# A change to a kernel

A Trainium2 kernel in Tile. Each change is traced through the code before it is run; then its result is given, and at the end why.

## The inputs

The reference program's inputs, by name, type and shape:

~~~text
x: float32 [4, 32, 128, 128]
L0_conv_norm1_w: float32 [1]
L0_conv_norm1_b: float32 [1]
L0_conv_Kcw: float32 [1, 32, 32, 17, 2]
L0_conv_Ksw: float32 [32, 1]
L0_conv_Qcw: float32 [1, 32, 32, 17, 2]
L0_conv_Qsw: float32 [32, 1]
L0_conv_Vcw: float32 [1, 32, 32, 17, 2]
L0_conv_Vsw: float32 [32, 1]
L0_conv_Pcw: float32 [32, 1, 64, 33, 2]
L0_conv_Psw: float32 [1, 32]
L0_conv_attn_w: float32 [1]
L0_conv_attn_b: float32 [1]
L0_conv_norm2_w: float32 [1]
L0_conv_norm2_b: float32 [1]
L0_conv_m0cw: float32 [1, 1, 64, 33, 2]
L0_conv_m0sw: float32 [1, 1]
L0_conv_m1cw: float32 [1, 1, 64, 33, 2]
L0_conv_m1sw: float32 [1, 1]
L0_conv_mon_w: float32 [1]
L0_conv_mon_b: float32 [1]
L1_attn_W1: float32 [256, 16]
L1_attn_b1: float32 [16]
L1_attn_w2: float32 [16, 1]
L1_attn_b2: float32 [1]
L1_ffn_router_w: float32 [128, 8]
L1_ffn_router_b: float32 [8]
L1_ffn_expert_w: float32 [8, 128, 128]
L1_ffn_expert_b: float32 [8, 128]
~~~

## The kernel

This version passes the check below. Parts that the changes do not touch are left out, as marked.

~~~python
import numpy as np
import concourse.bass as bass
import concourse.tile as tile
from concourse import mybir
from concourse.masks import make_identity
F32 = mybir.dt.float32
AF = mybir.ActivationFunctionType
ALU = mybir.AluOpType
AX = mybir.AxisListType
PSUM = bass.MemoryType.PSUM
P = 128
B, T, H, C = 4, 32, 128, 128
NH = 32
KX, KY = 64, 33
KA = 17
GI = 8
NPIX = H * C
# ... lines 18 to 20 left out
NE = 8
IC = 1024
NB = IC // P
# ... lines 24 to 28 left out
def _constants():
    w = np.arange(P)
    kx = np.concatenate([np.arange(32), np.arange(-32, 0)])
    ky = np.arange(KY)
    th = 2 * np.pi / P
    c, s = np.cos(th * np.outer(w, kx)), np.sin(th * np.outer(w, kx))
    rows = np.concatenate([c, -s, -c], 1)
# ... lines 36 to 47 stand in the diff
    comb = np.zeros((4, 32, 3, 32))
    comb[0, :, 0], comb[3, :, 0] = eye, -eye
    comb[1, :, 1], comb[2, :, 1] = eye, eye
    comb[:, :, 2] = -comb[:, :, 0]
    halves = np.concatenate([np.eye(64), np.eye(64)], 0)
# ... lines 53 to 64 stand in the diff
    groups = []
    a = 0
    for m in GROUP_SIZES:
        s = np.zeros((A + 1, 2**m), np.float32)
        for n in range(2**m):
            for i in range(m):
                s[a + i, n] = -1.0 if n >> i & 1 else 1.0
        groups.append(s)
        a += m
    groups[0][A] = 1.0
    return np.concatenate(groups, 1)
def _inv_std(nc, small, out, var, eps, nhalf):
    n = out.shape[1]
    ve = small.tile([P, n], F32, name="ve", tag=f"ve{n}")
# ... lines 79 to 85 stand in the diff
    pools.append(tc.tile_pool(name="l0_x", bufs=2))
    const, ps, images = (p.__enter__() for p in pools)
    def load(b):
        xt = images.tile([P, T, C], F32, name=f"x_{b}", tag="x")
        for g in range(0, T, GI):
            eng = nc.sync if g % 16 == 0 else nc.scalar
            eng.dma_start(out=xt[:, g : g + GI], in_=x[b, g : g + GI].rearrange("t w c -> w t c"))
        return xt
# ... lines 94 to 101 stand in the diff
        return cst[:, at[0] - n : at[0]]
# ... lines 103 to 109 stand in the diff
    ident = const.tile([P, P], F32, name="ident")
    make_identity(nc, ident)
    mean_w = const.tile([P, P], F32, name="mean_w")
    nc.vector.memset(mean_w, 0.5 / P)
    one_of_8 = const.tile([P, 39], F32, name="one_of_8")
    nc.vector.memset(one_of_8, 0.0)
# ... lines 116 to 154 stand in the diff
    gb = const.tile([P, 2, 2, NM], F32, name="gb")
    hs = const.tile([NH, 4], F32, name="hs")
    nc.scalar.dma_start(out=hs, in_=heads)
    ks, qs, vs, psw = (hs[:, i : i + 1] for i in range(4))
    pv = const.tile([2 * NH, 1], F32, name="pv")
    nc.scalar.dma_start(out=pv[:NH], in_=heads[:, 2:3])
    nc.scalar.dma_start(out=pv[NH:], in_=heads[:, 2:3])
    psw2 = const.tile([2 * NH, 1], F32, name="psw2")
    nc.scalar.dma_start(out=psw2[:NH], in_=heads[:, 3:4])
    nc.scalar.dma_start(out=psw2[NH:], in_=heads[:, 3:4])
    nc.vector.tensor_mul(pv, pv, psw2)
    work = [
        tc.tile_pool(name="l0_grp", bufs=2),
        tc.tile_pool(name="l0_small", bufs=1),
        tc.tile_pool(name="l0_modes", bufs=1),
    ]
    grp, small, modes = (p.__enter__() for p in work)
    pools += work
    flip = [0]
    def evacuate(out, in_):
        flip[0] = (flip[0] + 1) % 3
        if flip[0]:
            nc.scalar.copy(out, in_)
        else:
            nc.vector.tensor_copy(out, in_)
    def per_image(name):
        return small.tile([P, T], F32, name=name, tag=name)
    def scalars(op, name, a, b):
        out = per_image(name)
        if isinstance(b, float) or b.shape[1] == 1:
# ... lines 185 to 198 left out
    def stats(name, st):
        pk = small.tile([P, 2, T], F32, name="pk", tag="pk")
        sq = small.tile([P, T, 2], F32, name="pk_sq", tag="pk_sq")
        nc.vector.tensor_tensor(pk[:, 0], st[:, :, 1], st[:, :, 4], ALU.add)
        nc.vector.tensor_tensor(pk[:, 1], st[:, :, 2], st[:, :, 5], ALU.add)
        nc.vector.tensor_mul(sq, st[:, :, 1::3], st[:, :, 1::3])
        nc.vector.scalar_tensor_tensor(
            pk[:, 1], pk[:, 1], 1.0 / 64, sq[:, :, 0], ALU.mult, ALU.add
        )
        nc.vector.tensor_tensor(pk[:, 1], pk[:, 1], sq[:, :, 1], ALU.add)
        m = ps.tile([P, 2, T], F32, name="m", tag="wide")
        nc.tensor.matmul(m, mean_w, pk, start=True, stop=True)
        mean, var = per_image(f"{name}_mean"), per_image(f"{name}_var")
        nc.vector.tensor_copy(mean, m[:, 0])
        nc.vector.tensor_mul(var, mean, mean)
        nc.vector.tensor_tensor(var, m[:, 1], var, ALU.subtract)
        return mean, var
    def forward(images, c1, c2, take, change=None):
        n = c1.shape[1]
        z = grp.tile([P, GI, 192], F32, name="z", tag="z")
        for k in range(0, GI, 2):
            pz = ps.tile([P, 2, 192], F32, name="pz", tag="a")
            for j in range(2):
                nc.tensor.matmul(pz[:, j], images[k + j], rows, start=True, stop=True)
            evacuate(z[:, k : k + 2], pz)
        if change is not None:
            change(z)
        for k in range(0, GI, 4):
            px = ps.tile([P, 4, n], F32, name="px", tag="b")
            for j in range(4):
# ... lines 229 to 234 stand in the diff
            for j in range(4):
                nc.tensor.matmul(pv2[:, j], spec[:, k + j], inv, start=True, stop=True)
            v = grp.tile([2 * KY, 4, P], F32, name="v", tag="v", bufs=3)
            evacuate(v, pv2)
            four = ps.tile([P, 4, C], F32, name="four", tag="b")
            for j in range(4):
                nc.tensor.matmul(four[:, j], v[:, j], icol, start=True, stop=True)
            take(k, four)
# ... lines 243 to 245 left out
    GROUPS = range(0, T, GI)
    def sums(name, matrix, src):
        m = ps.tile(list(src.shape), F32, name=name, tag="wide")
        nc.tensor.matmul(m, matrix, src, start=True, stop=True)
        return m
    def one(name, n=1):
        return small.tile([P, n], F32, name=name, tag=name)
    def image_sums(b, xt):
        rows8 = ps.tile([64, 4, C], F32, name="rows8", tag="wide")
        for g in GROUPS:
            xx2 = grp.tile([P, GI, C], F32, name="xx2", tag="pr", bufs=6)
            nc.scalar.activation(xx2, xt[:, g : g + GI], AF.Square)
            for h in range(2):
                m = g // 4 + h
                for k, src in enumerate((xt[:, 4 * m : 4 * m + 4], xx2[:, 4 * h : 4 * h + 4])):
                    nc.tensor.matmul(
                        rows8[32 * k : 32 * k + 32],
                        one_of_8[:, 7 - m : 39 - m],
                        src,
# ... lines 265 to 267 left out
        ev = grp.tile([64, 4, C], F32, name="ev", tag="v", bufs=3)
        nc.scalar.copy(ev, rows8)
        s12 = ps.tile([P, 2, 512], F32, name="s12", tag="wide")[:, :, :T]
        for j in range(4):
            for k in range(2):
                r = slice(32 * k, 32 * k + 8)
                nc.tensor.matmul(s12[:, k, j::4], ev[r, j], ident[r, r], start=True, stop=True)
        sv = small.tile([P, 2, T], F32, name="sv", tag="pk_sq")
        nc.vector.tensor_copy(sv, s12)
        tot = one("tot", 2)
        nc.vector.tensor_reduce(tot, sv, AX.X, ALU.add)
        mg = sums("mg", group, tot)
# ... lines 280 to 283 left out
        nc.vector.tensor_tensor(gv, mg[:, 1:2], gv, ALU.subtract)
        gr, _ = inv_std("gn_r", gv, 1)
        gs = one("gs")
        nc.vector.tensor_mul(gs, gm, gr)
        both = small.tile([P, 2, 32], F32, name="both", tag="both")
        nc.vector.tensor_scalar(both[:, 0], of_group, gr, None, ALU.mult)
        nc.vector.tensor_scalar(both[:, 1], of_group, gs, -1.0, ALU.mult, ALU.mult)
        by_group = small.tile([P, 2, 32], F32, name="by_group", tag="by_group")
# ... lines 292 to 299 stand in the diff
        nc.vector.tensor_scalar(gs128, gs, 128.0, None, ALU.mult)
        gg = one("gg")
        nc.vector.tensor_mul(gg, gs, gs128)
        gr2 = one("gr2")
        nc.vector.tensor_mul(gr2, gr, gr)
        grs = one("grs")
        nc.vector.tensor_scalar(grs, gs, gr, -2.0, ALU.mult, ALU.mult)
        y12 = small.tile([P, 2, T], F32, name="y12", tag="pk")
        nc.vector.tensor_scalar(y12[:, 0], sv[:, 0], gr, gs128, ALU.mult, ALU.subtract)
# ... lines 309 to 312 left out
        nc.vector.tensor_scalar(y12, y12, 1.0 / NPIX, None, ALU.mult)
        my = sums("my", ones, y12)
        ym, yv = per_image("ym"), per_image("yv")
        nc.vector.tensor_copy(ym, my[:, 0])
        nc.vector.tensor_mul(yv, ym, ym)
        nc.vector.tensor_tensor(yv, my[:, 1], yv, ALU.subtract)
        yr, _ = inv_std("n1_r", yv)
        ysc = scalars(ALU.mult, "n1_s", yr, par[:, N1W : N1W + 1])
        return by_group, colg, m128, ysc
    normed = image_sums(0, loaded)
    prep_pool = tc.tile_pool(name="l0_prep", bufs=1)
    prep = prep_pool.__enter__()
    def padded(src, name, tag):
        raw = prep.tile([NH, 32, KA, 2], F32, name=f"{name}_raw", tag="raw", bufs=2)
        nc.sync.dma_start(out=raw, in_=src)
        out = []
        for ri in range(2):
            t = prep.tile([NH, KX, KA], F32, name=f"{name}_{ri}", tag=f"{tag}_{ri}")
            nc.gpsimd.memset(t, 0.0)
            nc.vector.tensor_copy(t[:, 0:16, :], raw[:, 0:16, :, ri])
            nc.vector.tensor_copy(t[:, 48:64, :], raw[:, 16:32, :, ri])
            c0 = prep.tile([NH, KX], F32, name=f"{name}_c0_{ri}", tag=f"c0_{ri}")
            nc.vector.tensor_copy(c0, t[:, :, 0])
            op = ALU.add if ri == 0 else ALU.subtract
            nc.vector.tensor_tensor(t[:, 1:, 0], c0[:, 1:], c0[:, :0:-1], op)
            nc.vector.tensor_scalar(t[:, 1:, 0], t[:, 1:, 0], 0.5, None, ALU.mult)
            if ri == 1:
                nc.vector.memset(t[:, 0:1, 0], 0.0)
            out.append(t)
        return out
    k_re, k_im = padded(kcw, "k", "k")
    q_re, q_im = padded(qcw, "q", "q")
    nc.vector.tensor_scalar(k_re, k_re, ks, None, ALU.add)
    nc.vector.tensor_scalar(q_re, q_re, qs, None, ALU.add)
    t1 = prep.tile([NH, KX, KA], F32, name="t1")
    t2 = prep.tile([NH, KX, KA], F32, name="t2")
    wd = prep.tile([NH, KA, 2, KX], F32, name="wd", tag="wd")
    for part, (a, b, c, d, op) in enumerate(
        (
            (q_re, k_re, q_im, k_im, ALU.add),
            (q_im, k_re, q_re, k_im, ALU.subtract),
        )
    ):
# ... lines 356 to 358 left out
        for half in range(2):
            view = wd[:, :, half, :].rearrange("n y x -> n x y")
            nc.vector.tensor_scalar(view, t1, 128.0, None, ALU.mult)
        nc.vector.tensor_scalar(wd[:, 0], wd[:, 0], 0.5, None, ALU.mult)
        dst = (w_re, w_im)[part]
        for y0 in range(0, KA, 16):
            n = min(16, KA - y0)
            pt = ps.tile([P, 16, NH], F32, name="pt", tag="a")
# ... lines 367 to 373 left out
    nc.vector.memset(w_re[96:97, 0], 0.0)
# ... lines 375 to 380 left out
    pq = ps.tile([NH, NH], F32, name="pq", tag="a")
    nc.tensor.matmul(pq, ones_n, qkd, start=True, stop=True)
    nc.vector.tensor_copy(qk, pq)
    def spectra_of_images(b, xt, normed):
        _, colg, m128, ysc = normed
        n = 1 + 2 * KY
        xx = modes.tile([P, T, n], F32, name=f"xx_{b}", tag="xx")
        for g in GROUPS:
            def scaled(k, px):
                i = slice(g + k, g + k + 4)
                nc.vector.tensor_tensor(
                    xx[:, i], px, ysc[:, i].unsqueeze(2).to_broadcast([P, 4, n]), ALU.mult
                )
            def less_mean(z):
                nc.vector.tensor_scalar(z[:, :, 0], z[:, :, 0], m128, None, ALU.subtract)
                nc.vector.tensor_scalar(z[:, :, P], z[:, :, P], m128, None, ALU.add)
            forward([xt[:, g + t] for t in range(GI)], colg[:, 0], colg[:, 1], scaled, less_mean)
        nc.vector.tensor_copy(xx[0:1, :, 1 + KY], par[0:1, N1B : N1B + 1].to_broadcast([1, T]))
        nc.vector.tensor_copy(xx[64:65, :, 1], par[64:65, N1B : N1B + 1].to_broadcast([1, T]))
        nc.vector.tensor_copy(xx[32:33, :, 0], xx[32:33, :, 1 + KY + 32])
        nc.vector.memset(xx[96:97, :, 0], 0.0)
        xd = dram.tile([T, 2, KX, KY], F32, name=f"xd_{b}")
        for part in range(2):
            nc.sync.dma_start(
                out=xd[:, part].rearrange("t x y -> x t y"),
                in_=xx[64 * part : 64 * part + 64, :, 1 + KY :],
            )
        xm = modes.tile([P, 2 * KA, T], F32, name=f"xm_{b}", tag="xm")
        for k, y0 in enumerate((1 + KY, 1)):
# ... lines 410 to 413 left out
    def value_weights():
        v_re, v_im = padded(vcw, "v", "k")
        pw = prep.tile([NH, KX, KY, 2], F32, name="pw")
        nc.sync.dma_start(out=pw, in_=pcw)
        p1 = prep.tile([NH, KX, KA], F32, name="p1", tag="q_0")
        nc.vector.tensor_scalar(p1, pw[:, :, :KA, 0], psw, None, ALU.add)
        gd = dram.tile([2, NH, NM], F32, name="gd")
        for ri, (b, d, op) in enumerate(
            ((v_re, v_im, ALU.subtract), (v_im, v_re, ALU.add))
        ):
            g = prep.tile([NH, KX, KY], F32, name=f"g{ri}", tag="wd")
            nc.scalar.activation(g, pw[:, :, :, ri], AF.Copy, scale=vs)
# ... lines 426 to 429 left out
            nc.sync.dma_start(out=gd[ri], in_=g.rearrange("n x y -> n (x y)"))
            for k in range(2):
                nc.sync.dma_start(
                    out=gb[:, k, ri],
                    in_=gd[ri, 16 * k : 16 * k + 16].unsqueeze(0).to_broadcast([8, 16, NM]),
                )
    def attention_weights(b, front):
        xx, xm, _ = front
        xs = per_image("xs")
        nc.vector.tensor_copy(xs, xx[:, :, 0])
        xp = ps.tile([P, KA, T], F32, name="xp", tag="wide")
# ... lines 441 to 443 left out
        so = ps.tile([T, T], F32, name="so", tag="wide")
        xh = per_image("xh")
        nc.vector.tensor_scalar(xh, xs, 0.5, None, ALU.mult)
        for yy in range(KA, 32):
            nc.tensor.matmul(so, xx[:, :, 1 + KY + yy], xx[:, :, 1 + KY + yy], start=yy == KA, stop=False)
        nc.tensor.matmul(so, xh, xs, start=False, stop=True)
        sod = grp.tile([T, T, T], F32, name="sod", tag="pr", bufs=6)
        nc.vector.tensor_tensor(
            sod,
            ident[:T, :T].unsqueeze(2).to_broadcast([T, T, T]),
            so.unsqueeze(1).to_broadcast([T, T, T]),
            ALU.mult,
        )
        sp = ps.tile([P, T, 16], F32, name="sp", tag="b")
        for yy in range(KA):
            xs_p = xp[:, yy].unsqueeze(2).to_broadcast(tt)
            xs_s = xm[:, yy].unsqueeze(2).to_broadcast(tt)
            pa = grp.tile(tt, F32, name="pa", tag="pr", bufs=6)
            pb = grp.tile(tt, F32, name="pb", tag="pr", bufs=6)
            for k, t in enumerate((pa, pb)):
                other = xm[:, k * KA + yy].unsqueeze(1).to_broadcast(tt)
# ... lines 465 to 468 left out
            for j, (wt, pp, h) in enumerate(
                (w, p, h) for w, p in ((w_re, pa), (w_im, pb)) for h in range(2)
# ... lines 471 to 478 left out
        spt = grp.tile([P, T, 16], F32, name="spt", tag="v", bufs=3)
        nc.scalar.copy(spt, sp)
        nn = [2 * NH, T, 16]
        sc = ps.tile(nn, F32, name="sc", tag="wide")
        for h in range(2):
# ... lines 484 to 490 left out
            nc.tensor.matmul(
                sc[32 * h : 32 * h + 32],
                halves[:, 32 * h : 32 * h + 32],
# ... lines 494 to 497 left out
        ph = grp.tile(nn, F32, name="ph", tag="pr", bufs=6)
        mx = small.tile([2 * NH, 16], F32, name="mx", tag="mx")
        nc.vector.tensor_reduce(mx, sc.rearrange("n s t -> n t s"), AX.X, ALU.max)
        nc.vector.tensor_tensor(ph, sc, mx.unsqueeze(1).to_broadcast(nn), ALU.subtract)
        nc.scalar.activation(ph, ph, AF.Exp)
        sm = small.tile([2 * NH, 16], F32, name="sm", tag="mx")
        nc.vector.tensor_reduce(sm, ph.rearrange("n s t -> n t s"), AX.X, ALU.add)
        nc.vector.reciprocal(sm, sm)
        nc.vector.tensor_tensor(ph, ph, sm.unsqueeze(1).to_broadcast(nn), ALU.mult)
        prd = dram.tile([2, T, 16, T], F32, name=f"prd_{b}")
        pr = big.tile([P, 4, 2, T], F32, name=f"pr_{b}", tag="prob")
# ... lines 509 to 514 left out
                    in_=ph[p0 : p0 + 16],
                )
            eng = nc.scalar if k else nc.sync
            eng.dma_start(
                out=pr[:, :, k], in_=prd[k].rearrange("(i s) n t -> (s n) i t", i=4)
            )
        return ph, pr
# ... lines 522 to 528 stand in the diff
    for b in range(B):
        xt = loaded
        by_group, _, _, ysc = normed
        xd = front[2]
        if b + 1 < B:
            loaded = load(b + 1)
        ph, pr = weights
        cp = per_image("cp")
        sel = scalars(ALU.mult, "sel", same, ysc)
        for h in range(2):
            r = slice(32 * h, 32 * h + 32)
            cm = ps.tile([P, T, 16], F32, name="cm", tag="a")
            nc.tensor.matmul(cm, pv[r].to_broadcast([NH, P]), ph[r], start=True, stop=True)
            cd = grp.tile([P, T, 16], F32, name="cd", tag="v", bufs=3)
            nc.vector.tensor_tensor(cd, cm, sel.unsqueeze(2).to_broadcast([P, T, 16]), ALU.mult)
            nc.vector.tensor_reduce(
                cp[:, 16 * h : 16 * h + 16], cd.rearrange("p s t -> p t s"), AX.X, ALU.add
            )
        nc.vector.tensor_add(cp, cp, same)
        bd = small.tile([P, 4, T], F32, name="bd", tag="bd")
        nc.vector.tensor_tensor(
            bd,
            block.unsqueeze(2).to_broadcast([P, 4, T]),
            cp.unsqueeze(1).to_broadcast([P, 4, T]),
            ALU.mult,
        )
        q = big.tile([P, T, C], F32, name=f"q_{b}", tag="q")
        def skips(c0):
            px = ps.tile([P, 4, P], F32, name="pxt", tag="a")
            for k in range(4):
                for j in range(4):
                    nc.tensor.matmul(
                        px[32 * j : 32 * j + 32, k],
# ... lines 562 to 566 left out
            xq = grp.tile([P, 4, P], F32, name="xq", tag="v", bufs=3)
            for k in range(4):
                g = c0 // 4 + k
                nc.scalar.activation(
                    xq[:, k],
                    px[:, k],
                    AF.Identity,
                    bias=by_group[:, 1, g : g + 1],
                    scale=by_group[:, 0, g : g + 1],
                )
            sk = ps.tile([P, 16, T], F32, name="sk", tag="b")
            for k in range(4):
                nc.tensor.matmul(
# ... lines 580 to 586 stand in the diff
            m = nk * KY
            po = ps.tile([P, NK * KY], F32, name="po", tag="a")[:, :m]
            for i in range(4):
                xb = late.tile([P, 2, NK * KY], F32, name="xb", tag="xb")[:, :, :m]
                for r in range(2):
                    nc.sync.dma_start(
                        out=xb[:, r],
                        in_=xd[8 * i : 8 * i + 8, r, x0 : x0 + nk]
                        .rearrange("s x y -> s (x y)")
                        .unsqueeze(1)
                        .to_broadcast([8, 16, m]),
                    )
                xw = ps.tile([P, 2, 512], F32, name="xw", tag="wide")[:, :, :m]
                for r in range(2):
                    nc.scalar.copy(xw[:, r], xb[:, r])
                for k in range(2):
                    for ri in range(2):
                        u = grp.tile([P, 2, NK * KY], F32, name="u", tag="pr", bufs=6)[:, :, :m]
                        gk = gb[:, k, ri, x0 * KY : x0 * KY + m].unsqueeze(1).to_broadcast([P, 2, m])
                        if (2 * k + ri + 4 * i) % 8 in (1, 4, 6):
# ... lines 607 to 609 left out
                        for r in range(2):
                            j = 2 * ri + r
                            nc.tensor.matmul(
                                po[32 * j : 32 * j + 32],
                                pr[:, i, k],
                                u[:, r],
                                start=i == 0 and k == 0,
                                stop=i == 3 and k == 1,
                            )
                if i % 2 and at_c < C:
# ... lines 620 to 626 stand in the diff
            for k in range(n):
                for part in range(2):
                    nc.tensor.matmul(
                        py[64 * part : 64 * part + 64, k],
                        rs[:, :, y0 + k],
                        comb[:, 32 * part : 32 * part + 64],
# ... lines 633 to 635 left out
            evacuate(yf[:, :, :, y0 : y0 + n].rearrange("p t r y -> p y r t"), py[:, :n])
        st = grp.tile([P, T, 6], F32, name="st", tag="st")
        for g in GROUPS:
            def add_p(k, four):
                i = slice(g + k, g + k + 4)
                nc.vector.tensor_tensor(q[:, i], q[:, i], four, ALU.add)
                for t in range(g + k, g + k + 4):
                    nc.vector.bn_stats(st[:, t], q[:, t])
            inverse(yf[:, g : g + GI].rearrange("p t r y -> p t (r y)"), add_p)
# ... lines 645 to 650 left out
        nc.vector.tensor_mul(r2, r2, ra)
        nc.vector.tensor_scalar(r2, r2, par[:, N2W : N2W + 1], None, ALU.mult)
        xr = xt
        def add_attention(g):
            for t in range(g, g + GI):
                nc.vector.scalar_tensor_tensor(
# ... lines 657 to 699 stand in the diff
        hq = scalars(ALU.mult, "hq", ve, r0)
        nc.vector.tensor_scalar(hq, hq, par[:, S0 : S0 + 1], None, ALU.mult)
        hs0 = scalars(ALU.mult, "hs0", r0, r2)
        hb = scalars(ALU.mult, "hb", r2, qm)
        nc.vector.tensor_scalar(hb, hb, -1.0, par[:, N2B : N2B + 1], ALU.mult, ALU.add)
        nc.vector.tensor_scalar(hb, hb, par[:, S0 : S0 + 1], None, ALU.mult)
        gl = big.tile([P, T, C], F32, name=f"g_{b}", tag="y")
        st = grp.tile([P, T, 6], F32, name="st", tag="st")
        for g in GROUPS:
            def gelu(k, four):
                for j in range(4):
                    t = g + k + j
                    nc.vector.scalar_tensor_tensor(
                        gl[:, t], q[:, t], hq[:, t : t + 1], four[:, j], ALU.mult, ALU.add
                    )
                    nc.scalar.activation(
                        gl[:, t],
                        gl[:, t],
                        AF.Gelu,
                        bias=hb[:, t : t + 1],
# ... lines 720 to 726 stand in the diff
            normed = image_sums(b + 1, loaded)
        glm, glv = stats("gl", st)
# ... lines 729 to 736 stand in the diff
        nc.vector.tensor_scalar(vc, vc, s1, 2.0, ALU.mult, ALU.mult)
        nc.vector.tensor_mul(v1, v1, r1)
        nc.vector.tensor_mul(v1, v1, r1)
        nc.vector.tensor_tensor(v1, v1, vc, ALU.add)
        nc.vector.tensor_scalar(vc, glv, s1, s1, ALU.mult, ALU.mult)
        nc.vector.tensor_tensor(v1, v1, vc, ALU.add)
        rm, _ = inv_std("rm", v1)
# ... lines 744 to 751 left out
        if b + 1 < B:
            weights = attention_weights(b + 1, front)
        for g in GROUPS:
            i = slice(g, g + GI)
            for t in range(g, g + GI):
# ... lines 757 to 761 left out
                    scale=c2[:, t : t + 1],
                )
            nc.gpsimd.tensor_tensor(xr[:, i], xr[:, i], gl[:, i], ALU.add)
            def last(k, four):
                for j in range(4):
                    t = g + k + j
# ... lines 768 to 774 stand in the diff
def layer1(tc, x1, w1t_in, signs, vec17, expert_w, expert_b, router_w, small_row, out):
    nc = tc.nc
    nblk = T
    pools = [
        tc.tile_pool(name="l1_const", bufs=1),
        tc.tile_pool(name="l1_keys", bufs=2),
        tc.tile_pool(name="l1_work", bufs=2),
        tc.tile_pool(name="l1_small", bufs=2),
        tc.tile_pool(name="l1_ps", bufs=1, space=PSUM),
    ]
    const, keys, work, small, ps = (p.__enter__() for p in pools)
# ... lines 786 to 789 left out
    nc.sync.dma_start(out=par, in_=small_row.partition_broadcast(P))
# ... lines 791 to 794 left out
    we = const.tile([P, NE, C], F32, name="we")
# ... lines 796 to 811 left out
    nc.vector.tensor_scalar(centre[:, :P], ident, 1.0 / C, None, ALU.subtract)
    nc.vector.memset(centre[:, P:], 1.0 / C)
    def misc(name):
        return ps.tile([P, 512], F32, name=name, tag="m")
    mean = const.tile([P, P], F32, name="mean")
    nc.vector.memset(mean, 1.0 / C)
    eb = work.tile([P, NE, C], F32, name="eb", tag="xt", bufs=1)
# ... lines 819 to 822 left out
    for w, row in (
        (wr, par[:, RB : RB + NE]),
        (we[:, :4].rearrange("p e c -> p (e c)"), eb[:, :4].rearrange("p e c -> p (e c)")),
        (we[:, 4:].rearrange("p e c -> p (e c)"), eb[:, 4:].rearrange("p e c -> p (e c)")),
    ):
        n = w.shape[1]
        pm = misc("pm")[:, :n]
        nc.tensor.matmul(pm, mean, w, start=True, stop=True)
        nc.vector.tensor_tensor(w, w, pm, ALU.subtract)
        nc.vector.scalar_tensor_tensor(w, row, 1.0 / C, w, ALU.mult, ALU.add)
# ... lines 833 to 847 left out
    one = const.tile([P, 1], F32, name="one1")
    nc.vector.memset(one, 1.0)
    pc = misc("pc")
    for k, m in enumerate((mk, mq)):
# ... lines 852 to 860 left out
    def norm_pieces(src, dst, nb, beside=True):
        st = small.tile([P, NB, 6], F32, name="st", tag="ln_st", bufs=3)
        mv = small.tile([P, NB, 2], F32, name="mv", tag="ln_mv", bufs=3)
        r = small.tile([P, NB], F32, name="r", tag="ln_r", bufs=3)
        mr = small.tile([P, NB], F32, name="mr", tag="ln_mr", bufs=3)
        engine = nc.gpsimd if beside else nc.vector
        def stats(k0):
            for k in range(k0, k0 + 2):
                nc.vector.bn_stats(st[:, k], src[:, k])
# ... lines 870 to 872 left out
        def scale():
            v = slice(0, nb)
            engine.tensor_scalar(r[:, v], mv[:, v, 1], 1e-5, None, ALU.add)
            nc.gpsimd.tensor_tensor(r[:, v], r[:, v], nhalf.to_broadcast([P, nb]), ALU.pow)
            engine.tensor_tensor(mr[:, v], mv[:, v, 0], r[:, v], ALU.mult)
            engine.tensor_scalar(mr[:, v], mr[:, v], 1.0, None, ALU.subtract)
        def apply(k0):
            for k in range(k0, k0 + 2):
                engine.tensor_scalar(
                    dst[:, k], src[:, k], r[:, k : k + 1], mr[:, k : k + 1], ALU.mult, ALU.subtract
                )
        sums = [(NONE, 0.6, 0.0, lambda k=k: stats(k)) for k in range(0, nb, 2)]
        after = [(NONE, 0.6, 0.0, lambda k=k: aggregate(k)) for k in range(0, nb, 4)]
# ... lines 886 to 889 left out
    def transpose_half(src, xt, h):
        pt = misc("pt")
        for j in range(4):
            nc.tensor.transpose(pt[:, j * P : (j + 1) * P], src[:, 4 * h + j, :], ident)
        nc.vector.tensor_copy(xt[:, h * 512 : (h + 1) * 512], pt)
    def prepare(b, i0, own, beside):
        kx, ke, kf = own
        xc = work.tile([P, NB, C], F32, name="xc", tag="xc", bufs=4)
        nc.sync.dma_start(out=xc, in_=x1[b, i0 : i0 + NB].rearrange("t w c -> w t c"))
        own_kx = kx[:, i0 : i0 + NB]
        xt = work.tile([P, IC], F32, name="xt", tag="xt", bufs=1)
        qe, qf = (work.tile([P, IC], F32, name=n, tag=n, bufs=3) for n in ("qe", "qf"))
        def exchange(dst, src):
            nc.sync.dma_start(out=dst[:64], in_=src[64:])
            nc.sync.dma_start(out=dst[64:], in_=src[:64])
        def as_keys(h):
            i = slice(i0 * P + h * 512, i0 * P + (h + 1) * 512)
            pz = misc("pz")
            nc.tensor.matmul(pz, mk, xt[:, h * 512 : (h + 1) * 512], start=True, stop=True)
            nc.scalar.activation(ke[:, i], pz, AF.Exp, bias=kbias)
            ks = work.tile([P, 512], F32, name="ks", tag="ks", bufs=1)
            nc.gpsimd.tensor_scalar(ks, ke[:, i], kmul, None, ALU.mult)
            exchange(kf[:, i], ks)
        def as_queries(h):
            i = slice(h * 512, (h + 1) * 512)
            pz = misc("pz")
# ... lines 916 to 919 left out
        sums, after = norm_pieces(xc, own_kx, NB, beside)
# ... lines 921 to 925 left out
    def finish(b, i0, nb, att):
# ... lines 927 to 929 left out
        def stat(tag):
            return small.tile([P, NB], F32, name=tag, tag=tag)[:, :nb]
# ... lines 932 to 949 left out
        hot1, hot2, wgt = (
            small.tile([P, NB, NE], F32, name=n, tag=n)[:, :nb] for n in ("hot1", "hot2", "wgt")
        )
        top1, top2, vm, w1 = (stat(n) for n in ("top1", "top2", "vm", "w1"))
        at = {}
# ... lines 955 to 979 left out
        def weights():
# ... lines 981 to 984 left out
        def experts(k, e0):
            px = misc("px").rearrange("p (e c) -> p e c", c=C)
# ... lines 987 to 998 left out
        sums, after = norm_pieces(xc, x2, nb)
# ... lines 1000 to 1023 left out
    sums = {}
# ... lines 1025 to 1036 left out
    def operands(u, part):
        c, h, _, _, parts = units[u]
        k, q = state[c][0][1 + part], state[c][1][part]
        for g, r0, n in ((0, 0, 64), (1, 64, 32), (2, 96, 32)):
            r0 = (r0 + 64 * part) % P
            for n_part, (jb, q0, c0, c1) in enumerate(parts):
                j = slice(jb * P, (jb + 1) * P)
                i = h * QC + q0
                yield g, n_part, c0, c1, k[r0 : r0 + n, j], q[r0 : r0 + n, i : i + c1 - c0]
    def products(u):
        todo = []
        if u < len(units):
            d = ps.tile([P, 3, 512], F32, name="d", tag="d")
            live[u, "d"] = d
            todo += [(d[:, g, c0:c1], g, p, k, q) for g, p, c0, c1, k, q in operands(u, 0)]
        if 0 <= u - 1 < len(units):
            n = ps.tile([P, 1, 512], F32, name="n0", tag="n0"), ps.tile(
# ... lines 1054 to 1062 left out
    def attend(u):
        c, h, _, is_last, parts = units[u]
        kx = state[c][0][0]
        if parts[0][0] == 0:
            sums[c, h] = ps.tile([P, 512], F32, name="po", tag="o")
# ... lines 1068 to 1078 left out
        if is_last:
            att = work.tile([P, QC], F32, name="att", tag="att", bufs=6)
            nc.vector.tensor_copy(att, po)
            sums[c, h] = att
    first_unit = [min(u for u, v in enumerate(units) if v[0] == c) for c in range(len(chunks))]
# ... lines 1084 to 1093 left out
    with tc.manual_schedule():
        for u in range(len(units) + 4):
            products(u)
            if u < len(units):
                lo = units[u][2]
                r = work.tile([P, 3, QC], F32, name="r", tag="r", bufs=3)
# ... lines 1100 to 1102 left out
            if 0 <= u - 1 < len(units):
# ... lines 1104 to 1106 left out
                for g, part in ((slice(0, 1), n[0]), (slice(1, 3), n[1])):
                    nc.vector.tensor_tensor(r[:, g, lo:], part[:, :, lo:], r[:, g, lo:], ALU.mult)
                e = work.tile([P, QC], F32, name="e", tag="e", bufs=5)
# ... lines 1110 to 1123 left out
            if 0 <= u - 4 < len(units):
                attend(u - 4)
                c, h, _, is_last, _ = units[u - 4]
                if is_last and c == len(chunks) - 1:
                    b, i0 = chunks[c]
                    ending.append((b, i0 + h * QB, QB, [sums[c, h]]))
                elif is_last and h == 1:
                    ending.append((*chunks[c], NB, [sums[c, h] for h in range(2)]))
# ... lines 1132 to 1134 left out
            if ending and (not ended or len(ended) == 1 and len(ended[0]) <= 2 * NB):
                ended.append(finish(*ending.pop(0)))
# ... lines 1137 to 1140 left out
            for pieces in queues:
                while pieces:
# ... lines 1143 to 1148 left out
                    if kind in (SOME, KEEPS) and keeper and keeper[0] is not pieces:
# ... lines 1150 to 1156 left out
        while ended or ending:
            if ending and (not ended or len(ended) == 1 and len(ended[0]) <= 2 * NB):
                ended.append(finish(*ending.pop(0)))
# ... lines 1160 to 1166 left out
def kernel(**inputs):
    import concourse.bacc as bacc
    from concourse.bass_utils import run_bass_kernel_spmd
    l0 = {k[8:]: np.asarray(v) for k, v in inputs.items() if k.startswith("L0_conv_")}
    l1 = {k[3:]: np.asarray(v) for k, v in inputs.items() if k.startswith("L1_")}
    by_p, inv_cols = _constants()
    row = [l0[k] for k in ("norm1_w", "norm1_b", "attn_w", "attn_b", "norm2_w", "norm2_b")]
# ... lines 1174 to 1188 stand in the diff
        "inv_cols": inv_cols,
        "w1t": np.transpose(l1["attn_W1"].reshape(2, P, A), (2, 0, 1)),
        "signs": _signs(),
        "vec17": np.stack(
            [
                np.concatenate([l1["attn_b1"].reshape(-1), np.zeros(1, np.float32)]),
                np.concatenate([l1["attn_w2"].reshape(-1), l1["attn_b2"].reshape(-1)]),
# ... lines 1196 to 1202 left out
    arrays = {f"in_{k}": np.ascontiguousarray(v) for k, v in arrays.items()}
    nc = bacc.Bacc("TRN2", target_bir_lowering=False, num_devices=1)
    t = {
        k[3:]: nc.dram_tensor(k, v.shape, mybir.dt.from_np(v.dtype), kind="ExternalInput").ap()
        for k, v in arrays.items()
    }
    out = nc.dram_tensor("out", (B, T, H, C), F32, kind="ExternalOutput").ap()
    with tile.TileContext(nc) as tc, tc.tile_pool(
        name="dram", bufs=1, space=bass.MemoryType.DRAM
    ) as dram:
# ... lines 1213 to 1219 stand in the diff
        )
        layer1(
            tc,
            x1,
            *(t[k] for k in ("w1t", "signs", "vec17", "expert_w", "expert_b", "router_w", "small_row")),
            out,
# ... lines 1226 to 1228 left out
~~~

## The check

Each version is built for the chip and then run in the instruction-level simulator with its race detector on. The run must end, and the outputs must be finite and agree with the reference within bounds. A version can fail by a data race, a semaphore race, a deadlock, NaN or inf, wrong values, a read of memory that it has not written, or a refusal by the build. The simulator fills memory that was never written with NaN and refuses most reads of bytes that still belong to an earlier tile. Tile gives a tile its slot at its first write; tiles of one tag take their slots in the order in which the code first writes them, while other ready work may be reordered; a deadlock over slots is found when the kernel is built. The race detector takes semaphore waits and drains, with what follows from them, as order. Queue order serves between TensorE's matmuls and transposes, except in the row-tile case below; on another engine it does not order a compute instruction's write after an earlier compute instruction's read, whatever the distance. It also counts as data races, when nothing orders them, two engines on one PSUM bank and 32-partition quadrant, reads included; two matmuls from different row tiles of one tiling mode into one bank and quadrant; and two Pool instructions in which different Q7 cores both read or both write the same 16 partitions, the cores being counted from each operand's start partition. A wait on an engine's compute instruction covers its earlier compute instructions. Most reads of SBUF or PSUM bytes last written under another tensor's name are refused, padding included.

## Change 1, to the kernel above

~~~diff
--- before.py
+++ after.py
@@ -36,12 +36,17 @@
     inv_rows = np.concatenate([c.T, -s.T], 0)
     angle = th * np.outer(w, ky)
     cc, cs = np.cos(angle), np.sin(angle)
-    cols1 = np.concatenate([cc[:, 32:33], cs, cc, -cs], 1) / NPIX
-    cols2 = np.concatenate([0 * cc[:, :1], -cc, cs, cc], 1) / NPIX
+    cols1 = np.concatenate([cc[:, 32:33], cs, cc], 1) / NPIX
+    cols2 = np.concatenate([0 * cc[:, :1], -cc, cs], 1) / NPIX
     twice = np.where(ky == 0, 1.0, 2.0)[:, None]
     re, im = twice * cc.T, -twice * cs.T
-    inv_cols = np.concatenate([re, im], 0)
+    inv_cols = np.zeros((KR, 2, P))
+    inv_cols[: 2 * KY, 0] = np.concatenate([re, im], 0)
+    inv_cols[:KY, 1], inv_cols[64:, 1] = re, -im
+    z = np.zeros((P, 31))
+    mcol = [np.concatenate(v, 1) / NPIX for v in ((cc, z, cs), (cs, z, -cc), (-cs, z, cc))]
     p = np.arange(P)
+    twice_p = np.where(p[:, None] % 64 == 0, 1.0, 2.0)
     same = (p[:, None] % 32 == np.arange(32)[None, :]).astype(np.float64)
     block = (p[:, None] // 32 == np.arange(4)[None, :]).astype(np.float64)
     eye = np.eye(32)
@@ -53,12 +58,13 @@
     group = (p[:, None] // 4 == p[None, :] // 4) / (4.0 * NPIX / C * T)
     of_group = p[:, None] // 4 == np.arange(32)[None, :]
     by_p = np.concatenate(
-        [rows, inv_rows, cols1, cols2, same, block, comb.reshape(P, 96), halves, group, of_group / 4],
+        [rows, inv_rows, cols1, cols2, *mcol, same, block, twice_p, comb.reshape(P, 96), halves, group, of_group / 4],
         1,
     )
     return by_p.astype(np.float32), inv_cols.astype(np.float32)
-NX = 1 + 3 * KY
-NCONST = 192 + 128 + 2 * NX + 32 + 4 + 96 + 64 + P + 32
+NX = 1 + 2 * KY
+KR = 64 + KY
+NCONST = 192 + 128 + 2 * NX + 3 * KR + 32 + 4 + 1 + 96 + 64 + P + 32
 NM = KX * KY
 NK = 13
 def _signs():
@@ -79,7 +85,7 @@
     nc.vector.tensor_scalar(ve, var, eps, None, ALU.add)
     nc.gpsimd.tensor_tensor(out, ve, nhalf.to_broadcast([P, n]), ALU.pow)
 def layer0(
-    tc, x, kcw, qcw, vcw, pcw, m0cw, m1cw, mcol0, heads, small_row, by_p, inv_cols, dram, x1
+    tc, x, kcw, qcw, vcw, pcw, modes_w, modes_m, heads, small_row, by_p, inv_cols, dram, x1
 ):
     nc = tc.nc
     pools = [tc.tile_pool(name="l0_const", bufs=1), tc.tile_pool(name="l0_ps", bufs=2, space=PSUM)]
@@ -94,8 +100,9 @@
     loaded = load(0)
     cst = const.tile([P, NCONST], F32, name="cst")
     nc.sync.dma_start(out=cst, in_=by_p)
-    icol = const.tile([2 * KY, P], F32, name="icol")
-    nc.sync.dma_start(out=icol, in_=inv_cols)
+    icols = const.tile([KR, 2, P], F32, name="icols")
+    nc.sync.dma_start(out=icols, in_=inv_cols)
+    icol, icol_m = icols[: 2 * KY, 0], icols[:, 1]
     at = [0]
     def columns(n):
         at[0] += n
@@ -103,7 +110,8 @@
     rows = columns(192)
     inv = columns(128)
     cols1, cols2 = columns(NX), columns(NX)
-    same, block = columns(32), columns(4)
+    mcol, mcol_re, mcol_im = columns(KR), columns(KR), columns(KR)
+    same, block, twice = columns(32), columns(4), columns(1)
     comb, halves, group, of_group = columns(96), columns(64), columns(P), columns(32)
     par = const.tile([P, NSMALL], F32, name="par")
     nc.sync.dma_start(out=par, in_=small_row.partition_broadcast(P))
@@ -116,39 +124,28 @@
     nc.vector.memset(one_of_8[:, 7:8], 1.0)
     ones = const.tile([P, P], F32, name="ones")
     nc.vector.memset(ones, 1.0)
-    mcw, energy, cross = [], [], []
-    for n, src in enumerate((m0cw, m1cw)):
-        t = const.tile([P, KY, 2], F32, name=f"mcw{n}_raw", tag="mcw_raw")
-        m = const.tile([P, 2], F32, name=f"mcol{n}")
-        for half in range(2):
-            rows_h = slice(half * KX, (half + 1) * KX)
-            nc.scalar.dma_start(out=t[rows_h], in_=src)
-            nc.scalar.dma_start(out=m[rows_h], in_=mcol0[n])
-        w = const.tile([P, 2, KY], F32, name=f"mcw{n}")
-        nc.vector.tensor_copy(w, t.rearrange("p y r -> p r y"))
-        mcw.append(w)
-        sq = const.tile([P, 2, KY], F32, name=f"msq{n}")
-        nc.vector.tensor_mul(sq, w, w)
-        en = const.tile([P, KY], F32, name=f"energy{n}")
-        nc.vector.tensor_tensor(en, sq[:, 0], sq[:, 1], ALU.add)
-        lone = const.tile([P, 1], F32, name=f"lone{n}")
-        nc.vector.tensor_scalar(lone, en[:, 0:1], 0.5, None, ALU.mult)
-        nc.vector.tensor_scalar(en, en, 2.0, None, ALU.mult)
-        h = const.tile([P, 2], F32, name=f"hermitian{n}")
-        nc.vector.tensor_tensor(h[:, 0:1], w[:, 0, 0:1], m[:, 0:1], ALU.add)
-        nc.vector.tensor_tensor(h[:, 1:2], w[:, 1, 0:1], m[:, 1:2], ALU.subtract)
-        nc.vector.tensor_scalar(h, h, 0.5, None, ALU.mult)
-        cr = const.tile([P, KY], F32, name=f"cross{n}")
-        nc.vector.tensor_scalar(cr, w[:, 0], 2.0, None, ALU.mult)
-        nc.vector.tensor_copy(cr[:, 0:1], h[:, 0:1])
-        nc.vector.tensor_mul(h, h, h)
-        nc.vector.tensor_tensor(en[:, 0:1], h[:, 0:1], h[:, 1:2], ALU.add)
+    mre, mim, cross = [], [], []
+    for n in range(2):
+        w = const.tile([KR, 2, KX], F32, name=f"mw{n}")
+        nc.vector.memset(w, 0.0)
+        m = const.tile([KR, 2, KX], F32, name=f"mm{n}", tag="mm")
         for r in (0, 64):
-            nc.vector.tensor_copy(en[r + 32 : r + 33, 0:1], lone[r + 32 : r + 33])
-            for v in (en, cr):
-                nc.vector.memset(v[r : r + 1, 0:1], 0.0)
-        energy.append(en)
-        cross.append(cr)
+            nc.scalar.dma_start(out=w[r : r + KY], in_=modes_w[n])
+            nc.scalar.dma_start(out=m[r : r + 1], in_=modes_m[n])
+        for r in (0, 64):
+            for k in (slice(1, 32), slice(33, 64)):
+                h = w[r : r + 1, :, k]
+                nc.vector.tensor_tensor(h[:, 0], h[:, 0], m[r : r + 1, 0, k], ALU.add)
+                nc.vector.tensor_tensor(h[:, 1], h[:, 1], m[r : r + 1, 1, k], ALU.subtract)
+                nc.vector.tensor_scalar(h, h, 0.5, None, ALU.mult)
+            nc.vector.memset(w[r : r + 1, :, 0:1], 0.0)
+        wi = const.tile([KR, 2, KX], F32, name=f"mi{n}")
+        nc.vector.tensor_scalar(wi[:, 0], w[:, 1], -1.0, None, ALU.mult)
+        nc.vector.tensor_copy(wi[:, 1], w[:, 1])
+        mre.append(w[:, 0])
+        mim.append(wi)
+    cross = const.tile([KR, KX], F32, name="cross")
+    nc.vector.tensor_scalar(cross, mre[1], twice[:KR], None, ALU.mult)
     w_re = const.tile([P, KA, NH], F32, name="w_re")
     w_im = const.tile([P, KA, NH], F32, name="w_im")
     qk = const.tile([NH, NH], F32, name="qk")
@@ -229,6 +226,29 @@
                 nc.tensor.matmul(px[:, j], z[:, k + j, :P], c1, start=True, stop=False)
                 nc.tensor.matmul(px[:, j], z[:, k + j, 64:], c2, start=False, stop=True)
             take(k, px)
+    def forward_rows(images, take):
+        z = grp.tile([P, GI, 2, KX], F32, name="zr", tag="z")
+        for k in range(0, GI, 4):
+            pz = ps.tile([P, 4, P], F32, name="pz4", tag="a")
+            for j in range(4):
+                nc.tensor.matmul(pz[:, j], images[k + j], rows[:, :P], start=True, stop=True)
+            evacuate(z[:, k : k + 4].rearrange("p t r x -> p t (r x)"), pz)
+            px = ps.tile([KR, 4, 2, KX], F32, name="px4", tag="b")
+            four = slice(k, k + 4)
+            nc.tensor.matmul(px, mcol, z[:, four], start=True, stop=False)
+            nc.tensor.matmul(px[:, :, 0], mcol_re, z[:, four, 1], start=False, stop=False)
+            nc.tensor.matmul(px[:, :, 1], mcol_im, z[:, four, 0], start=False, stop=True)
+            take(k, px)
+    def inverse_rows(spec, take):
+        for k in range(0, GI, 4):
+            pv2 = ps.tile([P, 4, P], F32, name="pv4", tag="a")
+            for j in range(4):
+                nc.tensor.matmul(pv2[:, j], spec[:, k + j], icol_m, start=True, stop=True)
+            v = grp.tile([P, 4, P], F32, name="vr", tag="v", bufs=3)
+            evacuate(v, pv2)
+            four = ps.tile([P, 4, C], F32, name="four4", tag="b")
+            nc.tensor.matmul(four, inv, v, start=True, stop=True)
+            take(k, four)
     def inverse(spec, take):
         for k in range(0, GI, 4):
             pv2 = ps.tile([2 * KY, 4, P], F32, name="pv2", tag="a")
@@ -292,8 +312,8 @@
         nc.vector.tensor_copy(by_group, sums("bg", ones, both))
         n = 1 + 2 * KY
         colg = small.tile([P, 2, n], F32, name="colg", tag="colg")
-        nc.vector.tensor_scalar(colg[:, 0], cols1[:, :n], gr, None, ALU.mult)
-        nc.vector.tensor_scalar(colg[:, 1], cols2[:, :n], gr, None, ALU.mult)
+        nc.vector.tensor_scalar(colg[:, 0], cols1, gr, None, ALU.mult)
+        nc.vector.tensor_scalar(colg[:, 1], cols2, gr, None, ALU.mult)
         m128 = one("m128")
         nc.vector.tensor_scalar(m128, gm, 128.0, None, ALU.mult)
         gs128 = one("gs128")
@@ -522,7 +542,7 @@
     front = spectra_of_images(0, loaded, normed)
     value_weights()
     prep_pool.__exit__(None, None, None)
-    work = [tc.tile_pool(name="l0_big", bufs=1), tc.tile_pool(name="l0_xb", bufs=4)]
+    work = [tc.tile_pool(name="l0_big", bufs=1), tc.tile_pool(name="l0_xb", bufs=3)]
     big, late = (p.__enter__() for p in work)
     pools += work
     weights = attention_weights(0, front)
@@ -580,7 +600,8 @@
                     sk[:, 4 * k : 4 * k + 4], xq[:, k], bd, start=True, stop=True
                 )
             nc.scalar.copy(q[:, :, c0 : c0 + 16], sk.rearrange("w c t -> w t c"))
-        rs = big.tile([P, KX, KY], F32, name=f"rs_{b}", tag="rs")
+        both = big.tile([P, 2, NM], F32, name=f"rs_{b}", tag="spec")
+        rs = both[:, 0].rearrange("p (x y) -> p x y", y=KY)
         at_c = 0
         for x0 in range(0, KX, NK):
             nk = min(NK, KX - x0)
@@ -620,7 +641,7 @@
                     skips(at_c)
                     at_c += 16
             nc.scalar.copy(rs[:, x0 : x0 + nk].rearrange("p x y -> p (x y)"), po)
-        yf = big.tile([P, T, 2, KY], F32, name=f"yf_{b}", tag="spec")
+        yf = both[:, 1].rearrange("p (t r y) -> p t r y", t=T, r=2)
         for y0 in range(0, KY, 8):
             n = min(8, KY - y0)
             py = ps.tile([P, 8, 2, T], F32, name="py", tag="b")
@@ -657,43 +678,56 @@
                     xr[:, t], q[:, t], ra[:, t : t + 1], xr[:, t], ALU.mult, ALU.add
                 )
         def spectra(layer, src):
-            w = mcw[layer]
-            spec = big.tile([P, T, 2 * KY], F32, name="spec", tag="spec")
-            sq = big.tile([P, 2, T, KY], F32, name="sqx", tag=("y", "rs")[layer])
-            shape = [P, 4, 2, KY]
-            def over_modes(ri):
-                return w[:, ri].unsqueeze(1).unsqueeze(1).to_broadcast(shape)
-            def halves(t):
-                return t.rearrange("p t (r y) -> p t r y", r=2)
+            spec = big.tile([KR, T, 2, KX], F32, name="spec", tag="spec")
+            sq = big.tile([KR, 2, T // 2, 2, KX], F32, name="sqs", tag="yq"[layer])
+            shape = [KR, 4, 2, KX]
+            w_re = mre[layer].unsqueeze(1).unsqueeze(1).to_broadcast(shape)
+            w_im = mim[layer].unsqueeze(1).to_broadcast(shape)
+            def square(n, t, src):
+                r = slice(64, KR) if t >= 16 else slice(0, 64)
+                k = t % 16
+                nc.scalar.activation(sq[r, n, k : k + 4], src[r], AF.Square)
             for g in GROUPS:
                 def weighted(k, px):
                     i = slice(g + k, g + k + 4)
-                    part = grp.tile([P, 4, 2 * KY], F32, name="part", tag="part", bufs=3)
-                    nc.scalar.activation(sq[:, 0, i], px[:, :, KY : 2 * KY], AF.Square)
+                    part = grp.tile(shape, F32, name="part", tag="part", bufs=2)
+                    if layer:
+                        square(1, g + k, px)
+                    nc.vector.tensor_tensor(spec[:, i], px, w_re, ALU.mult)
+                    nc.vector.tensor_tensor(part, px[:, :, ::-1], w_im, ALU.mult)
+                    nc.gpsimd.tensor_tensor(spec[:, i], spec[:, i], part, ALU.add)
+                    square(0, g + k, spec[:, i])
+                forward_rows([src[:, g + t] for t in range(GI)], weighted)
+            return spec, sq
+        def weighed(name, sq, weights=None):
+            s = small.tile([KR, T // 2], F32, name=f"{name}_s", tag=f"{name}_s")
+            for k in range(0, T // 2, 8):
+                part = sq[:, k : k + 8]
+                if weights is not None:
                     nc.vector.tensor_tensor(
-                        halves(spec[:, i]), halves(px[:, :, KY:]), over_modes(0), ALU.mult
+                        part,
+                        part,
+                        weights.unsqueeze(1).unsqueeze(1).to_broadcast([KR, 8, 2, KX]),
+                        ALU.mult,
                     )
-                    nc.vector.tensor_tensor(
-                        halves(part), halves(px[:, :, : 2 * KY]), over_modes(1), ALU.mult
-                    )
-                    nc.gpsimd.tensor_tensor(spec[:, i], spec[:, i], part, ALU.add)
-                forward([src[:, g + t] for t in range(GI)], cols1[:, 1:], cols2[:, 1:], weighted)
-            nc.vector.memset(spec[0:1, :, 0], 0.0)
-            return spec, sq
-        def weighed(name, sq, weights):
-            t = sq[:, 1]
-            nc.vector.tensor_tensor(
-                t, sq[:, 0], weights.unsqueeze(1).to_broadcast([P, T, KY]), ALU.mult
-            )
-            s = per_image(f"{name}_s")
-            nc.vector.tensor_reduce(s, t, AX.X, ALU.add)
+                else:
+                    for r in (0, 64):
+                        lone = part[r : r + 1, :, :, 32]
+                        nc.gpsimd.tensor_scalar(lone, lone, 0.5, None, ALU.mult)
+                nc.vector.tensor_reduce(
+                    s[:, k : k + 8], part.rearrange("p t r x -> p t (r x)"), AX.X, ALU.add
+                )
             m = ps.tile([P, T], F32, name="ms", tag="wide")
-            nc.tensor.matmul(m, ones, s, start=True, stop=True)
+            by_row = (twice if weights is None else ones[:, 0:1]).to_broadcast([P, P])
+            for h in range(2):
+                r = slice(64 * h, 64 * h + KY)
+                i = slice(16 * h, 16 * h + 16)
+                nc.tensor.matmul(m[:, i], by_row[r], s[r], start=True, stop=True)
             out = per_image(name)
             nc.vector.tensor_copy(out, m)
             return out
         spec, sq = spectra(0, q)
-        v0 = weighed("v0", sq, energy[0])
+        v0 = weighed("v0", sq[:, 0])
         nc.vector.tensor_mul(v0, v0, r2)
         nc.vector.tensor_mul(v0, v0, r2)
         r0, ve = inv_std("r0", v0)
@@ -720,7 +754,7 @@
                         scale=hs0[:, t : t + 1],
                     )
                     nc.vector.bn_stats(st[:, t], gl[:, t])
-            inverse(spec[:, g : g + GI], gelu)
+            inverse_rows(spec[:, g : g + GI].rearrange("p t r x -> p t (r x)"), gelu)
             add_attention(g)
         logarithms()
         if b + 1 < B:
@@ -729,8 +763,8 @@
         spec, sq = spectra(1, gl)
         if b + 1 < B:
             front = spectra_of_images(b + 1, loaded, normed)
-        v1 = weighed("v1", sq, energy[1])
-        vc = weighed("vc", sq, cross[1])
+        v1 = weighed("v1", sq[:, 0])
+        vc = weighed("vc", sq[:, 1], cross)
         r1, _ = inv_std("r1", v1)
         s1 = par[:, S1 : S1 + 1]
         nc.vector.tensor_mul(vc, vc, r1)
@@ -768,7 +802,7 @@
                     nc.vector.scalar_tensor_tensor(
                         xr[:, t], four[:, j], c3[:, t : t + 1], xr[:, t], ALU.mult, ALU.add
                     )
-            inverse(spec[:, i], last)
+            inverse_rows(spec[:, i].rearrange("p t r x -> p t (r x)"), last)
             nc.sync.dma_start(out=x1[b, i].rearrange("t w c -> w t c"), in_=xr[:, i])
     for p in reversed(pools):
         p.__exit__(None, None, None)
@@ -1174,15 +1208,15 @@
     row += [l0["mon_w"], l0["mon_b"], l0["m0sw"], l0["m1sw"], l1["attn_b2"]]
     row += [l1["attn_b1"], l1["attn_w2"], l1["ffn_router_b"]]
     heads = [l0["Ksw"], l0["Qsw"], l0["Vsw"], l0["Psw"].reshape(NH, 1)]
+    mode_weights = [l0[k][0, 0] for k in ("m0cw", "m1cw")]
     arrays = {
         "x": np.asarray(inputs["x"]),
         "kcw": l0["Kcw"][0],
         "qcw": l0["Qcw"][0],
         "vcw": l0["Vcw"][0],
         "pcw": l0["Pcw"][:, 0],
-        "m0cw": l0["m0cw"][0, 0],
-        "m1cw": l0["m1cw"][0, 0],
-        "mcol0": np.stack([l0[k][0, 0, -np.arange(KX) % KX, 0] for k in ("m0cw", "m1cw")]),
+        "modes_w": np.stack([np.transpose(w, (1, 2, 0)) for w in mode_weights]),
+        "modes_m": np.stack([w[-np.arange(KX) % KX, 0].T[None] for w in mode_weights]),
         "heads": np.concatenate(heads, 1),
         "small_row": np.concatenate([r.reshape(-1) for r in row]),
         "by_p": by_p,
@@ -1213,7 +1247,7 @@
         x1 = dram.tile([B, T, H, C], F32, name="x1")
         layer0(
             tc,
-            *(t[k] for k in ("x", "kcw", "qcw", "vcw", "pcw", "m0cw", "m1cw", "mcol0")),
+            *(t[k] for k in ("x", "kcw", "qcw", "vcw", "pcw", "modes_w", "modes_m")),
             *(t[k] for k in ("heads", "small_row", "by_p", "inv_cols")),
             dram,
             x1,
~~~

### Trace

1. The hunks, in order.
- `_constants`: `cols1`/`cols2` shrink to 67 columns; `inv_cols` becomes [97, 2, 128]; three `mcol` blocks of 97 columns and `twice_p` join `by_p`.
- `NX` = 67, `KR` = 97, new `NCONST`.
- `layer0` takes `modes_w`, `modes_m`.
- `icols` [97, 2, 128] with views `icol`, `icol_m`; new `columns` calls.
- Mode weights: tiles `mw{n}`, `mm{n}` (tag "mm"), `mi{n}`, `cross`.
- New `forward_rows` (SBUF tag "z"; PSUM "a", "b") and `inverse_rows` ("a", "v", "b").
- `colg` reads the whole of `cols1`, `cols2`.
- `l0_xb` goes to 3 buffers.
- `rs` and `yf` become halves of `both`, tag "spec".
- `spectra`: `spec` [97, 32, 2, 64], `sq` [97, 2, 16, 2, 64] under tag "y" or "q"; new `square`.
- `weighed`: tile `s` [97, 16], reduces, two matmuls into `ms` (tag "wide").
- Callers and host arrays follow.

2. Constants. `by_p` holds 192 + 128 + 67 + 67 + 3·97 + 32 + 4 + 1 + 96 + 64 + 128 + 32 columns, term for term the new `NCONST`. Each `mcol` block is 33 + 31 + 33 = 97 wide. The `columns` calls follow the concatenation order. `inv_cols[64:, 1]` has 33 rows, as `im` does. `colg` uses n = 67 = `NX`. The counts agree.

3. Weights. `w` is memset before the two DMAs into rows 0:33 and 64:97, so rows 33:64 are zero and `wi` and `cross` read only written bytes. `m` is written on partitions 0 and 64 and read there alone. `h` and `m[r : r + 1]` start on the same partition. `mm1` takes the "mm" slot after the last read of `mm0`, which depends on nothing later. Host shapes are [33, 2, 64] and [1, 2, 64], matching the destinations.

4. `forward_rows`. `pz` is 4·128 fp32 per partition, one bank; `px` is 4·2·64 = 512 fp32, one bank. The first matmul has `start=True` and covers the whole of `px`, setting the bits on all its columns; the two strided matmuls then accumulate. All three contract over 128 partitions, so one row tile is in use. With A and C the cosine and sine column sums, rows 0:33 give r0 = A·zre + C·zim and r1 = A·zim − C·zre, the real and imaginary parts. Rows 64:97 give r0 = C·zre − A·zim (minus the imaginary part) and r1 = A·zre + C·zim (the real part). Rows 33:64 are written as zeros.

5. Weighting. `spec` r0 = px0·wre − px1·wim and r1 = px1·wre + px0·wim, by `wi[:, 0] = -w[:, 1]` and the `::-1` view. That is a complex product in rows 0:33, and (−Yim, Yre) in rows 64:97. GpSimd adds `spec` and `part`, both in SBUF. ScalarE (`square(1, ...)`) and VectorE both read `px`; they share one tile, and Tile serializes two engines on one bank of a tile. In `inverse_rows`, `icol_m` has `re` on rows 0:33, zeros on 33:64 and `-im` on 64:97, against finite `spec` rows. `pv2` and `four` each fill one bank.

6. Slots. Does tag "spec" or "q" form a cycle? `both` is last read by `inverse(yf...)`, before `spec` of layer 0 is written. `sq` of layer 0 takes "y" and is last read in `weighed("v0")`; `gl` is written afterwards and needs `r0` from `v0` anyway. `sq` of layer 1 takes "q" after `gelu` and `add_attention` have read `q`; the next `q` comes after `v1` and `vc`. No printed line closes a cycle. The deciding lines of the `late` loop need one `xb` at a time, so 3 buffers serve. Tag "spec" grows from 8448 B to 16896 B, tag "rs" (8448 B) goes, "xb" drops 3432 B, `part` goes from 3·1056 B to 2·2048 B; the total cannot be formed.

7. Who writes `sq`? `square` picks `r = slice(64, KR) if t >= 16 else slice(0, 64)`. For t = 0, 4, 8, 12 it writes rows 0:64 at k = 0..15; for t = 16..28 it writes rows 64:97 at k = 0..15. All 97 rows of `sq[:, 0]` are covered in both layers, and of `sq[:, 1]` in layer 1, where `vc` reads it. The reduces at k = 0 and k = 8 therefore fill all of `s`. The `lone` halving runs on one partition in place, at 0 and then at 64. No unwritten byte is read here.

8. The matmuls in `weighed`. The lines are `m = ps.tile([P, T], F32, name="ms", tag="wide")` and `nc.tensor.matmul(m[:, i], by_row[r], s[r], start=True, stop=True)`.
- h = 0: operands on partitions 0:33, output columns 0:16, bytes 0..63, partitions 0..127.
- h = 1: operands on partitions 64:97, output columns 16:32, bytes 64..127, partitions 0..127.

The Trainium skill, "TensorE: Matmul & The Clock Gate", states that the row of the tile position is where `lhsT` and `rhs` start in SBUF. These are rows 0 and 64, with the same 33-row contraction and 128-column output, hence the same tiling mode and different row tiles. `m` is 128 B per partition, so both outputs lie in one bank, on all four quadrants. The Trainium skill, "PSUM — Partial Sum Buffer", says that different row tiles cannot use one bank at once, that software has to synchronize them, and that disjoint columns do not help.

9. Does anything order the two? They are neighbours on TensorE. The second reads `s[64:97]`, written by the same two `tensor_reduce` calls as `s[0:33]`, so it waits on nothing that follows the first matmul. Tile gives two TensorE instructions queue order only, and the check does not accept that across row tiles. Another such pair in the kernel avoids this: `s12` is [P, 2, 512], which puts k = 0 (rows 0:8) and k = 1 (rows 32:40) in separate banks. The `cm` loop takes a fresh tile for each h. The removed code issued a single matmul into `m`. The pair is an unordered bank conflict.

10. Operands. `by_row[r]` is a stride-0 stationary operand, made like `pv[r].to_broadcast([NH, P])`; its partition step is one row. The second `start=True` clears bits only, so columns 0:16 keep their data. The old `memset(spec[0:1, :, 0], 0.0)` is replaced by the zero at `w[r : r + 1, :, 0:1]`, and it carried no wait that others need.

11. Weighing. The printed lines show no refusal, no slot cycle and no unwritten read. The bank conflict of steps 8 and 9 is present on every schedule and is first met in `weighed("v0", sq[:, 0])` for b = 0, before any output could be compared. An SBUF overflow or a refused access pattern at build time remains possible but is not shown. The run is expected to fail with a data race on `ms`.

Verdict before the run: it fails with a data race (chance of passing: 10 in 100).

### Result

The version failed with a data race.

~~~text
PsumBankConflict: PSUM bank conflict (core 0): PE WRITE(ms_1863) and the earlier PE WRITE(ms_1863) both use PSUM bank 0, partitions 0-31, and nothing orders them: the earlier instruction is PE instruction #769 and engine PE is only synchronized with PE instructions through #763. PSUM collision: two Tensor Engine matmuls from different row tiles (stationary operands at SBUF partitions 0 and 64, tiling mode 64x128) write the same PSUM bank quadrant (partitions 0-127 and 0-127) without ordering. The PE array runs different row tiles of one tiling mode concurrently; on trn2 this is NRT error 1004 (PSUM_COLLISION) at 4 or more fp32 columns per matmul and silently wrong sums at 1-2 columns.
Prior Instruction I-1864 :  PE Matmult wait:S[DVE_49]>=360 out=[dt.float32@ms_1863_set:[[32, 128], [1, 16]]] in=[dt.float32@v0_s_1856_set:[[16, 33], [1, 16]], dt.float32@cst_72_set+781:[[1102, 33], [0, 128]]] start_tensor_calc=True stop_tensor_calc=True tile_size=(64, 128) tile_position=(0, 0) 
Current Instruction I-1865 :  PE Matmult out=[dt.float32@ms_1863_set+16:[[32, 128], [1, 16]]] in=[dt.float32@v0_s_1856_set+1024:[[16, 33], [1, 16]], dt.float32@cst_72_set+71309:[[1102, 33], [0, 128]]] start_tensor_calc=True stop_tensor_calc=True tile_size=(64, 128) tile_position=(64, 0)  update:S[PE_49]+=7
~~~

## Trying a fix

Steps 8 and 9 found this: `I-1864` and `I-1865` are the h = 0 and h = 1 matmuls into `ms_1863`, row tiles 0 and 64, both in bank 0. Each half needs its own bank, as `s12` already has; no other printed pair shows the slip.

~~~diff
--- before.py
+++ after.py
@@ -718,12 +718,11 @@
                     s[:, k : k + 8], part.rearrange("p t r x -> p t (r x)"), AX.X, ALU.add
                 )
-            m = ps.tile([P, T], F32, name="ms", tag="wide")
+            m = ps.tile([P, 2, 512], F32, name="ms", tag="wide")[:, :, : T // 2]
             by_row = (twice if weights is None else ones[:, 0:1]).to_broadcast([P, P])
             for h in range(2):
                 r = slice(64 * h, 64 * h + KY)
-                i = slice(16 * h, 16 * h + 16)
-                nc.tensor.matmul(m[:, i], by_row[r], s[r], start=True, stop=True)
+                nc.tensor.matmul(m[:, h], by_row[r], s[r], start=True, stop=True)
             out = per_image(name)
-            nc.vector.tensor_copy(out, m)
+            nc.vector.tensor_copy(out.rearrange("p (h t) -> p h t", h=2), m)
             return out
         spec, sq = spectra(0, q)
~~~

The two outputs start 2048 bytes apart, so each row tile has a bank to itself. `s12` already has this shape under tag "wide", so PSUM does not grow, and the copy keeps image order. The main risk is a hidden fault: the GpSimd halving of `lone` at partition 64 is served by core 0, while whole-tile Pool work there uses core 4; in `v1` nothing printed surely orders it against neighbouring Pool work. Chance of passing: 70 in 100.

The patched version passed the check.

The run confirms that no unordered bank conflict on `ms` remains and that the build accepts the two-bank tile and the strided copy; it was not run on a chip. This is a cure without added waits: the two row tiles may still overlap. `ms` now spans two banks, in a slot that `s12` already makes that large. The simulator reported no race on the `lone` halving either, which does not show what orders it.

## Why change 1 failed

The rule that decides the case is in the Trainium skill, "PSUM — Partial Sum Buffer": different row tiles must not write one bank and quadrant at once, and software has to keep them apart. Before the change a single matmul, `ones` against `s`, wrote `ms`, so there was no second row tile.

A chip would be harmed too: at 16 fp32 columns per matmul, that page and the message both give error 1004 (not run).

The trace in hindsight. The trace's forecast was right, and steps 8 and 9 decided it; the place that step 11 named, `weighed("v0", sq[:, 0])`, is the one the message shows. Step 6 rested on left-out lines for `xb`, and could not form the SBUF total. The runs settle the doubts of steps 6 and 11: the build found space, accepted the access patterns and met no slot cycle. The patched version keeps the lines of steps 3 to 7, so their arithmetic holds in the simulator within the check's bounds.

To carry over. When matmuls take operands sliced by partition, compare their start partitions and the banks and quadrants of their outputs: matmuls from different row tiles of one tiling mode need separate banks, separate quadrants, or a wait or an explicit drain between them, since disjoint columns do not separate them.
